# First raw-Bass version of the fused WKV plus gated-FFN layer: five engine programs, hand-placed semaphores and split-precision float32r matmuls

A Trainium2 kernel in raw Bass, reviewed for correctness before it was run.

## The reference

~~~python
import numpy as np
import jax
import jax.numpy as jnp
def _softmax(x, axis=-1):
    return jax.nn.softmax(x, axis=axis)
def _gelu(x):
    return jax.nn.gelu(x, approximate=True)
def _silu(x):
    return jax.nn.silu(x)
def _sigmoid(x):
    return jax.nn.sigmoid(x)
def _layernorm(x, axis=-1, eps=1e-05):
    m = jnp.mean(x, axis=axis, keepdims=True)
    v = jnp.var(x, axis=axis, keepdims=True)
    return (x - m) / jnp.sqrt(v + eps)
def _scatter_add(tgt, idx, src, axis=0):
    return tgt.at[idx].add(src)
def _segment_sum(src, seg, n):
    return jax.ops.segment_sum(src, seg, n)
kernel_name = 'mk_xattn_ffn_d1_seqx_r8_bc0f2d'
def setup_inputs(seed: int=0):
    np.random.seed(seed)
    _w = jnp.asarray
    def _rec_inputs():
        import jax
        import jax.numpy as jnp
        _rk = jax.random.key(seed)
        x = 0.000341 + 1 * jax.random.normal(jax.random.fold_in(_rk, 1), (16, 128, 256), jnp.float32)
        _lenS = 128 - jax.random.randint(jax.random.fold_in(_rk, 7), (16,), 0, max(1, 128 // 4) + 1, jnp.int32)
        _lenS2 = 128 - jax.random.randint(jax.random.fold_in(_rk, 8), (16,), 0, max(1, 128 // 4) + 1, jnp.int32)
        _ctx_2048P = jax.random.normal(jax.random.fold_in(_rk, 11), (16, 16, 256), jnp.float32)
        _ctx_2048c = jax.random.dirichlet(jax.random.fold_in(_rk, 511), 0.3 * jnp.ones((16,), jnp.float32), (16, 128))
        _ctx_2048t = jnp.einsum('bsk,bkd->bsd', _ctx_2048c, _ctx_2048P)
        _ctx_2048t = _ctx_2048t * jax.lax.rsqrt(jnp.mean(jnp.square(_ctx_2048t)) + 1e-12) * 0.953939
        ctx_2048 = -1.47943e-05 + 1.00017 * (_ctx_2048t + 0.3 * jax.random.normal(jax.random.fold_in(_rk, 611), (16, 128, 256), jnp.float32))
        return (x, ctx_2048)
    x, ctx_2048 = _rec_inputs()
    def _L0_xattn_setup():
        import jax, jax.numpy as jnp
        import numpy as np
        def _wkv(time_decay, time_first, k, v):
            w = -jnp.exp(time_decay)
            u = time_first
            B, T, C = k.shape
            aa = jnp.zeros((B, C), dtype=k.dtype)
            bb = jnp.zeros((B, C), dtype=k.dtype)
            pp = jnp.full((B, C), -1e+38, dtype=k.dtype)
            def step(carry, kv_t):
                aa, bb, pp = carry
                kt, vt = kv_t
                ww = u + kt
                q = jnp.maximum(pp, ww)
                e1 = jnp.exp(pp - q)
                e2 = jnp.exp(ww - q)
                y_t = (e1 * aa + e2 * vt) / (e1 * bb + e2)
                ww2 = pp + w
                q2 = jnp.maximum(ww2, kt)
                e1b = jnp.exp(ww2 - q2)
                e2b = jnp.exp(kt - q2)
                new_carry = (e1b * aa + e2b * vt, e1b * bb + e2b, q2)
                return (new_carry, y_t)
            ks = jnp.transpose(k, (1, 0, 2))
            vs = jnp.transpose(v, (1, 0, 2))
            _, ys = jax.lax.scan(step, (aa, bb, pp), (ks, vs))
            return jnp.transpose(ys, (1, 0, 2))
        key = jax.random.key(seed)
        k1, k2, k3, k4 = jax.random.split(key, 4)
        B, T, C = (8, 128, 256)
        return {'batch_size': B, 'seq_len': T, 'embedding_dim': C, 'time_decay': jax.random.normal(k1, (C,), dtype=jnp.float32), 'time_first': jax.random.normal(k2, (C,), dtype=jnp.float32), 'k': jax.random.normal(k3, (B, T, C), dtype=jnp.float32), 'v': jax.random.normal(k4, (B, T, C), dtype=jnp.float32)}
    _L0_xattn_all = _L0_xattn_setup()
    _L0_xattn_in = {k: v for k, v in _L0_xattn_all.items() if k in ('time_decay', 'time_first')}
    del _L0_xattn_all
    def _L0_ffn_setup():
        import jax, jax.numpy as jnp
        import numpy as np
        HIDDEN = 256
        INTER = 704
        B, S = (2, 256)
        def _ternary(key, shape):
            return jax.random.randint(key, shape, -1, 2).astype(jnp.float32)
        key = jax.random.key(seed)
        ks = jax.random.split(key, 7)
        x = jax.random.normal(ks[0], (B, S, HIDDEN), dtype=jnp.float32)
        gate_w = _ternary(ks[1], (INTER, HIDDEN))
        up_w = _ternary(ks[2], (INTER, HIDDEN))
        down_w = _ternary(ks[3], (HIDDEN, INTER))
        gate_s = jax.random.uniform(ks[4], (INTER,), minval=0.01, maxval=0.1, dtype=jnp.float32)
        up_s = jax.random.uniform(ks[5], (INTER,), minval=0.01, maxval=0.1, dtype=jnp.float32)
        down_s = jax.random.uniform(ks[6], (HIDDEN,), minval=0.01, maxval=0.1, dtype=jnp.float32)
        return {'x': x, 'gate_w': gate_w, 'up_w': up_w, 'down_w': down_w, 'gate_s': gate_s, 'up_s': up_s, 'down_s': down_s}
    _L0_ffn_all = _L0_ffn_setup()
    _L0_ffn_in = {k: v for k, v in _L0_ffn_all.items() if k in ('gate_w', 'up_w', 'down_w', 'gate_s', 'up_s', 'down_s')}
    del _L0_ffn_all
    return {'x': x, 'ctx_2048': ctx_2048, 'L0_xattn_time_decay': _L0_xattn_in['time_decay'], 'L0_xattn_time_first': _L0_xattn_in['time_first'], 'L0_ffn_gate_w': _L0_ffn_in['gate_w'], 'L0_ffn_up_w': _L0_ffn_in['up_w'], 'L0_ffn_down_w': _L0_ffn_in['down_w'], 'L0_ffn_gate_s': _L0_ffn_in['gate_s'], 'L0_ffn_up_s': _L0_ffn_in['up_s'], 'L0_ffn_down_s': _L0_ffn_in['down_s']}
def reference(x, ctx_2048, L0_xattn_time_decay, L0_xattn_time_first, L0_ffn_gate_w, L0_ffn_up_w, L0_ffn_down_w, L0_ffn_gate_s, L0_ffn_up_s, L0_ffn_down_s):
    import jax
    import jax.numpy as jnp
    def _L0_xattn_ref(batch_size, seq_len, embedding_dim, time_decay, time_first, k, v):
        import jax, jax.numpy as jnp
        import numpy as np
        def _wkv(time_decay, time_first, k, v):
            w = -jnp.exp(time_decay)
            u = time_first
            B, T, C = k.shape
            aa = jnp.zeros((B, C), dtype=k.dtype)
            bb = jnp.zeros((B, C), dtype=k.dtype)
            pp = jnp.full((B, C), -1e+38, dtype=k.dtype)
            def step(carry, kv_t):
                aa, bb, pp = carry
                kt, vt = kv_t
                ww = u + kt
                q = jnp.maximum(pp, ww)
                e1 = jnp.exp(pp - q)
                e2 = jnp.exp(ww - q)
                y_t = (e1 * aa + e2 * vt) / (e1 * bb + e2)
                ww2 = pp + w
                q2 = jnp.maximum(ww2, kt)
                e1b = jnp.exp(ww2 - q2)
                e2b = jnp.exp(kt - q2)
                new_carry = (e1b * aa + e2b * vt, e1b * bb + e2b, q2)
                return (new_carry, y_t)
            ks = jnp.transpose(k, (1, 0, 2))
            vs = jnp.transpose(v, (1, 0, 2))
            _, ys = jax.lax.scan(step, (aa, bb, pp), (ks, vs))
            return jnp.transpose(ys, (1, 0, 2))
        assert seq_len <= 128
        return _wkv(time_decay, time_first, k, v)
    def _L0_ffn_ref(x, gate_w, up_w, down_w, gate_s, up_s, down_s):
        import jax, jax.numpy as jnp
        import numpy as np
        HIDDEN = 256
        INTER = 704
        B, S = (2, 256)
        def _ternary(key, shape):
            return jax.random.randint(key, shape, -1, 2).astype(jnp.float32)
        b, s, h = x.shape
        xf = x.reshape(b * s, h)
        g = jnp.einsum('th,ih->ti', xf, gate_w) * gate_s
        u = jnp.einsum('th,ih->ti', xf, up_w) * up_s
        hdn = jax.nn.silu(g) * u
        out = jnp.einsum('ti,hi->th', hdn, down_w) * down_s
        return out.reshape(b, s, -1)
    x = x + _L0_xattn_ref(16, 128, 256, L0_xattn_time_decay, L0_xattn_time_first, _layernorm(x, axis=-1), ctx_2048)
    x = x + _L0_ffn_ref(_layernorm(x, axis=-1), L0_ffn_gate_w, L0_ffn_up_w, L0_ffn_down_w, L0_ffn_gate_s, L0_ffn_up_s, L0_ffn_down_s)
    return x
_drawn_inputs = setup_inputs
def setup_inputs(seed=0):
    import zlib
    import numpy as np
    out = dict(_drawn_inputs(seed))
    spreads = {}
    factors = {}
    for name, (base, spread) in spreads.items():
        noise = np.random.default_rng([zlib.crc32(name.encode()), seed]).standard_normal(out[name].shape)
        drawn = base * np.exp(spread * noise) if base else spread * noise
        out[name] = jnp.asarray(drawn.astype(out[name].dtype))
    for name, factor in factors.items():
        out[name] = (out[name] * factor).astype(out[name].dtype)
    return out
~~~

## The kernel

A first version; none has passed the check yet.

The kernel runs the whole layer in one launch. Layernorm feeds a WKV recurrence done as two `tensor_tensor_scan` calls per unit of two sequences. A second layernorm then feeds the ternary FFN, with float32r matmuls on a high and a low half of each activation. Work is software-pipelined over four groups of 512 tokens, and `PLAN` fixes the order of steps on each engine so that the FFN of one group overlaps the recurrence of later ones. Every cross-engine and same-engine dependence is carried by a counting semaphore whose target follows from the unit or chunk index.

~~~python
from contextlib import ExitStack
import concourse.bass as bass
from concourse import mybir
ALU = mybir.AluOpType
ACT = mybir.ActivationFunctionType
F32 = mybir.dt.float32
F32R = mybir.dt.float32r
I32 = mybir.dt.int32
AX_X = mybir.AxisListType.X
P = 128
B, T, C = 16, 128, 256
INTER = 704
CC = C // P
UB = 2
UT = UB * T
UNITS = B // UB
GU = 2
GT = GU * UT
GROUPS = UNITS // GU
SEG = CC * UB
PITCH = T + 1
FULL = INTER // P
REST = INTER - FULL * P
MC = FULL + 1
GUC = 2 * FULL + 1
EPS = 1e-5
F_MAX = 70.0
V_TD, V_TF, V_GS, V_US, V_DS = 0, CC, 2 * CC, 2 * CC + MC, 2 * CC + 2 * MC
V_N = V_DS + CC
assert 2 * REST == P and GT == 512
def build(nc, x_tok, x_ch, v_ch, w_gu, w_d, vecs, out_ch):
    with ExitStack() as ctx:
        def sb(name, shape, dt=F32):
            return ctx.enter_context(nc.sbuf_tensor(name, shape, dt))
        def psum(name, shape):
            return ctx.enter_context(nc.psum_tensor(name, shape, F32))
        def sem(name):
            return ctx.enter_context(nc.semaphore(name))
        xt = sb("xt", [P, B, C])
        xc = sb("xc", [P, CC, B * T])
        vc = sb("vc", [P, CC, B * T])
        wgu = sb("wgu", [P, CC * GUC * P])
        wgu_hi = sb("wgu_hi", [P, CC, GUC, P], F32R)
        wgu_lo = sb("wgu_lo", [P, CC, GUC, P], F32R)
        wd = sb("wd", [P, MC * C])
        wd_hi = sb("wd_hi", [P, MC, C], F32R)
        wd_lo = sb("wd_lo", [P, MC, C], F32R)
        vec = sb("vec", [P, V_N])
        ident = sb("ident", [P, P])
        ones = sb("ones", [P, 1])
        mhalf = sb("mhalf", [P, UB])
        decay = sb("decay", [P, SEG, PITCH])
        edc = sb("edc", [P, CC])
        dcol = sb("dcol", [P, CC])
        tfc = sb("tfc", [P, CC])
        nsc = sb("nsc", [P, CC])
        fcol = sb("fcol", [P, CC])
        wbits = sb("wbits", [P, 2], I32)
        wlow = sb("wlow", [P, 2], I32)
        wany = sb("wany", [P, 2])
        flag = sb("flag", [1, 2], I32)
        st1 = sb("st1", [P, UB, 6])
        mv1 = sb("mv1", [P, 2, UB, 2])
        ve1 = sb("ve1", [P, 2, UB])
        rs1 = sb("rs1", [P, 2, UB])
        kn = sb("kn", [P, 2, UB, C])
        ek = sb("ek", [P, 2, SEG, PITCH])
        pk = sb("pk", [P, 2, SEG, PITCH])
        sa = sb("sa", [P, SEG, PITCH])
        sbb = sb("sbb", [P, SEG, PITCH])
        num = sb("num", [P, 2, SEG, T])
        den = sb("den", [P, 2, SEG, T])
        lden = sb("lden", [P, SEG, T])
        rden = sb("rden", [P, 2, SEG, T])
        yk = sb("yk", [P, SEG, T])
        st2 = sb("st2", [P, UB, 6])
        mv2 = sb("mv2", [P, UB, 2])
        ve2 = sb("ve2", [P, UB])
        rs2 = sb("rs2", [P, UB])
        nb2 = sb("nb2", [P, UB])
        nt = sb("nt", [P, UB, C])
        xh = sb("xh", [P, 2, CC, GT], F32R)
        xl = sb("xl", [P, 2, CC, GT], F32R)
        sil = sb("sil", [P, 2, GT])
        h = sb("h", [P, 2, GT])
        hh = sb("hh", [P, FULL, GT], F32R)
        hl = sb("hl", [P, FULL, GT], F32R)
        hx = sb("hx", [P, GT], F32R)
        ps_k = psum("ps_k", [P, CC, UB, T])
        ps_x = psum("ps_x", [P, 512])
        ps_f = psum("ps_f", [P, 2, 2, GT])
        ps_d = psum("ps_d", [P, CC, GT])
        s_vec = sem("s_vec")
        s_xt = [sem(f"s_xt{g}") for g in range(GROUPS)]
        s_xc = [sem(f"s_xc{g}") for g in range(GROUPS)]
        s_vc = [sem(f"s_vc{g}") for g in range(GROUPS)]
        s_wgu, s_wd = sem("s_wgu"), sem("s_wd")
        s_out = sem("s_out")
        s_const = sem("s_const")
        s_ident = sem("s_ident")
        s_ones = sem("s_ones")
        s_zero = sem("s_zero")
        s_edc, s_dcol, s_tfc, s_f = sem("s_edc"), sem("s_dcol"), sem("s_tfc"), sem("s_f")
        s_decay = sem("s_decay")
        s_whi = sem("s_whi")
        s_wbits, s_wlow, s_wany, s_wcnt, s_flag = (sem(n) for n in ("s_wbits", "s_wlow", "s_wany", "s_wcnt", "s_flag"))
        s_wlo = sem("s_wlo")
        s_st1, s_mv1, s_ve1, s_rs1, s_kn = (sem(n) for n in ("s_st1", "s_mv1", "s_ve1", "s_rs1", "s_kn"))
        s_kT, s_ek, s_pk, s_pad = (sem(n) for n in ("s_kT", "s_ek", "s_pk", "s_pad"))
        s_sb, s_sa, s_den, s_num, s_ln, s_rd, s_yk, s_x1 = (sem(n) for n in (
            "s_sb", "s_sa", "s_den", "s_num", "s_ln", "s_rd", "s_yk", "s_x1"))
        s_x1T, s_st2, s_mv2, s_ve2, s_rs2, s_nb2, s_nt, s_nT, s_xh, s_xl = (sem(n) for n in (
            "s_x1T", "s_st2", "s_mv2", "s_ve2", "s_rs2", "s_nb2", "s_nt", "s_nT", "s_xh", "s_xl"))
        s_gu, s_sil, s_h, s_hh, s_hl, s_dn = (sem(n) for n in ("s_gu", "s_sil", "s_h", "s_hh", "s_hl", "s_dn"))
        s_fin = sem("s_fin")
        def unit_cols(u):
            return slice(u * UT, (u + 1) * UT)
        def unit_view(t, u):
            return t[:, :, unit_cols(u)].rearrange("p c (b t) -> p c b t", t=T)
        def seqs(t):
            return t.rearrange("p (c b) t -> p c b t", c=CC)
        block = ctx.enter_context(nc.Block())
        @block.sync
        def _(sp):
            def load_group(g):
                bs = slice(g * GU * UB, (g + 1) * GU * UB)
                ts = slice(g * GT, (g + 1) * GT)
                sp.dma_start(xt[:, bs, :], x_tok[bs, :, :].rearrange("b t c -> t b c")).then_inc(s_xt[g], 16)
                sp.dma_start(vc[:, :, ts], v_ch[:, ts].rearrange("(k p) n -> p k n", p=P)).then_inc(s_vc[g], 16)
                sp.dma_start(xc[:, :, ts], x_ch[:, ts].rearrange("(k p) n -> p k n", p=P)).then_inc(s_xc[g], 16)
            sp.dma_start(vec[:, :], vecs).then_inc(s_vec, 16)
            load_group(0)
            sp.dma_start(wgu[:, :], w_gu).then_inc(s_wgu, 16)
            sp.dma_start(wd[:, :], w_d).then_inc(s_wd, 16)
            for g in range(1, GROUPS):
                load_group(g)
            for g in range(GROUPS):
                for c in range(CC):
                    sp.wait_ge(s_fin, CC * g + c + 1)
                    sp.dma_start(out_ch[c * P:(c + 1) * P, g * GT:(g + 1) * GT],
                                 xc[:, c, g * GT:(g + 1) * GT]).then_inc(s_out, 16)
            sp.wait_ge(s_out, 16 * GROUPS * CC)
        @block.gpsimd
        def _(pool):
            nc.gpsimd.memset(mhalf[:, :], -0.5).then_inc(s_const, 1)
            nc.gpsimd.memset(ident[:, :], 0.0).then_inc(s_const, 1)
            pool.wait_ge(s_const, 2)
            nc.gpsimd.affine_select(out=ident[:, :], in_=ident[:, :], compare_op=ALU.not_equal, fill=1.0,
                                    base=0, pattern=[[-1, P]], channel_multiplier=1).then_inc(s_ident, 1)
            def rstd1(u):
                pool.wait_ge(s_ve1, u + 1)
                if u >= 2:
                    pool.wait_ge(s_kn, u - 1)
                nc.gpsimd.tensor_tensor(rs1[:, u % 2, :], ve1[:, u % 2, :], mhalf[:, :], ALU.pow).then_inc(s_rs1, 1)
            def weigh(u):
                pool.wait_ge(s_ek, u + 1)
                if u % GU == 0:
                    pool.wait_ge(s_vc[u // GU], 16)
                if u >= 2:
                    pool.wait_ge(s_num, u - 1)
                v = vc[:, :, unit_cols(u)].rearrange("p c (b t) -> p c b t", t=T)
                nc.gpsimd.tensor_tensor(seqs(pk[:, u % 2, :, 1:PITCH]), seqs(ek[:, u % 2, :, 1:PITCH]), v,
                                        ALU.mult).then_inc(s_pk, 1)
            def mix(u):
                pool.wait_ge(s_num, u + 1)
                pool.wait_ge(s_rd, u + 1)
                if u >= 1:
                    pool.wait_ge(s_x1, u)
                nc.gpsimd.tensor_tensor(yk[:, :, :], num[:, u % 2, :, :], rden[:, u % 2, :, :],
                                        ALU.mult).then_inc(s_yk, 1)
                if u % GU == 0:
                    pool.wait_ge(s_xc[u // GU], 16)
                pool.wait_ge(s_yk, u + 1)
                nc.gpsimd.tensor_tensor(unit_view(xc, u), unit_view(xc, u), seqs(yk[:, :, :]),
                                        ALU.add).then_inc(s_x1, 1)
            def rstd2(u):
                pool.wait_ge(s_ve2, u + 1)
                if u >= 1:
                    pool.wait_ge(s_nt, u)
                nc.gpsimd.tensor_tensor(rs2[:, :], ve2[:, :], mhalf[:, :], ALU.pow).then_inc(s_rs2, 1)
            def low(g, m):
                n = MC * g + m
                pool.wait_ge(s_hh, n + 1)
                if g >= 1:
                    pool.wait_ge(s_dn, n - MC + 1)
                nc.gpsimd.tensor_tensor(hl[:, m, :], h[:, m % 2, :], hh[:, m, :].bitcast(F32),
                                        ALU.subtract).then_inc(s_hl, 1)
            PLAN.gpsimd(rstd1=rstd1, weigh=weigh, mix=mix, rstd2=rstd2, low=low)
        @block.scalar
        def _(act):
            act.wait_ge(s_vec, 16)
            nc.scalar.activation(edc[:, :], vec[:, V_TD:V_TD + CC], ACT.Exp).then_inc(s_edc, 1)
            act.wait_ge(s_edc, 1)
            nc.scalar.activation(dcol[:, :], edc[:, :], ACT.Exp, scale=-1.0).then_inc(s_dcol, 1)
            act.wait_ge(s_tfc, 2)
            nc.scalar.activation(fcol[:, :], tfc[:, :], ACT.Exp).then_inc(s_f, 1)
            def expk(u):
                act.wait_ge(s_kT, u + 1)
                if u >= 2:
                    act.wait_ge(s_num, u - 1)
                for c in range(CC):
                    last = nc.scalar.activation(ek[:, u % 2, c * UB:(c + 1) * UB, 1:PITCH], ps_k[:, c, :, :],
                                                ACT.Exp, bias=nsc[:, c:c + 1])
                last.then_inc(s_ek, 1)
            def recip(u):
                act.wait_ge(s_den, u + 1)
                if u >= 1:
                    act.wait_ge(s_rd, u)
                nc.scalar.activation(lden[:, :, :], den[:, u % 2, :, :], ACT.Ln).then_inc(s_ln, 1)
                act.wait_ge(s_ln, u + 1)
                if u >= 2:
                    act.wait_ge(s_yk, u - 1)
                nc.scalar.activation(rden[:, u % 2, :, :], lden[:, :, :], ACT.Exp, scale=-1.0).then_inc(s_rd, 1)
            def norm2(u):
                act.wait_ge(s_nb2, u + 1)
                if u >= 1:
                    act.wait_ge(s_nT, u)
                for b in range(UB):
                    last = nc.scalar.activation(nt[:, b, :], ps_x[:, b * C:(b + 1) * C], ACT.Identity,
                                                scale=rs2[:, b:b + 1], bias=nb2[:, b:b + 1])
                last.then_inc(s_nt, 1)
            def high_n(u):
                g = u // GU
                act.wait_ge(s_nT, u + 1)
                if g >= 2:
                    act.wait_ge(s_gu, MC * (g - 1))
                o = (u % GU) * UT
                nc.scalar.activation(xh[:, g % 2, :, o:o + UT], ps_x[:, :].rearrange("p (c n) -> p c n", c=CC),
                                     ACT.Copy).then_inc(s_xh, 1)
            def silu(g, m):
                n = MC * g + m
                act.wait_ge(s_gu, n + 1)
                if n >= 2:
                    act.wait_ge(s_h, n - 1)
                if m < FULL:
                    nc.scalar.activation(sil[:, m % 2, :], ps_f[:, m % 2, 0, :], ACT.Silu,
                                         scale=vec[:, V_GS + m:V_GS + m + 1]).then_inc(s_sil, 1)
                else:
                    nc.scalar.activation(sil[REST:P, m % 2, :], ps_f[0:REST, m % 2, 0, :], ACT.Silu,
                                         scale=vec[0:REST, V_GS + m:V_GS + m + 1]).then_inc(s_sil, 1)
            def high_h(g, m):
                n = MC * g + m
                act.wait_ge(s_h, n + 1)
                if g >= 1:
                    act.wait_ge(s_dn, n - MC + 1)
                if m < FULL:
                    nc.scalar.activation(hh[:, m, :], h[:, m % 2, :], ACT.Copy).then_inc(s_hh, 1)
                else:
                    nc.scalar.activation(hx[REST:P, :], h[REST:P, m % 2, :], ACT.Copy).then_inc(s_hh, 1)
            PLAN.scalar(expk=expk, recip=recip, norm2=norm2, high_n=high_n, silu=silu, high_h=high_h)
        @block.vector
        def _(dve):
            nc.vector.memset(decay[:, :, :], 0.0).then_inc(s_zero, 1)
            nc.vector.memset(ones[:, :], 1.0).then_inc(s_ones, 1)
            dve.wait_ge(s_vec, 16)
            nc.vector.tensor_scalar(tfc[:, :], vec[:, V_TF:V_TF + CC], F_MAX, None, ALU.min).then_inc(s_tfc, 1)
            dve.wait_ge(s_tfc, 1)
            nc.vector.tensor_scalar(nsc[:, :], tfc[:, :], 0.0, -1.0, ALU.max, ALU.mult).then_inc(s_tfc, 1)
            def decay_tile():
                dve.wait_ge(s_zero, 1)
                dve.wait_ge(s_dcol, 1)
                for c in range(CC):
                    cols = decay[:, c * UB:(c + 1) * UB, 2:PITCH]
                    last = nc.vector.tensor_scalar(cols, cols, dcol[:, c:c + 1], None, ALU.add)
                last.then_inc(s_decay, 1)
            def weights_high(k):
                dve.wait_ge((s_wgu, s_wd)[k], 16)
                dst = (wgu_hi[:, :, :, :].rearrange("p c m n -> p (c m n)"), wd_hi[:, :, :].rearrange("p m n -> p (m n)"))[k]
                nc.vector.tensor_copy(dst, (wgu, wd)[k][:, :]).then_inc(s_whi, 1)
            def weights_check():
                for k, w in enumerate((wgu, wd)):
                    dve.wait_ge((s_wgu, s_wd)[k], 16)
                    nc.vector.tensor_reduce(wbits[:, k:k + 1], w[:, :].bitcast(I32), AX_X,
                                            ALU.bitwise_or).then_inc(s_wbits, 1)
                dve.wait_ge(s_wbits, 2)
                nc.vector.tensor_scalar(wlow[:, :], wbits[:, :], 0xFFF, None, ALU.bitwise_and).then_inc(s_wlow, 1)
                dve.wait_ge(s_wlow, 1)
                nc.vector.tensor_scalar(wany[:, :], wlow[:, :], 0.0, None, ALU.is_gt).then_inc(s_wany, 1)
            def stats1(u):
                if u % GU == 0:
                    dve.wait_ge(s_xt[u // GU], 16)
                if u >= 1:
                    dve.wait_ge(s_mv1, u)
                for b in range(UB):
                    last = nc.vector.bn_stats(st1[:, b, :], xt[:, u * UB + b, :])
                last.then_inc(s_st1, 1)
                dve.wait_ge(s_st1, u + 1)
                for b in range(UB):
                    last = nc.vector.bn_aggr(mv1[:, u % 2, b, :], st1[:, b, :])
                last.then_inc(s_mv1, 1)
                dve.wait_ge(s_mv1, u + 1)
                if u >= 2:
                    dve.wait_ge(s_rs1, u - 1)
                nc.vector.tensor_scalar(ve1[:, u % 2, :], mv1[:, u % 2, :, 1], EPS, None, ALU.add).then_inc(s_ve1, 1)
            def norm1(u):
                dve.wait_ge(s_rs1, u + 1)
                if u >= 2:
                    dve.wait_ge(s_kT, u - 1)
                for b in range(UB):
                    last = nc.vector.tensor_scalar(kn[:, u % 2, b, :], xt[:, u * UB + b, :], mv1[:, u % 2, b, 0:1],
                                                   rs1[:, u % 2, b:b + 1], ALU.subtract, ALU.mult)
                last.then_inc(s_kn, 1)
            def scan(u):
                s = u % 2
                dve.wait_ge(s_ek, u + 1)
                nc.vector.tensor_copy(ek[:, s, :, 0:1], ek[:, s, :, 1:2]).then_inc(s_pad, 1)
                dve.wait_ge(s_pk, u + 1)
                nc.vector.tensor_copy(pk[:, s, :, 0:1], pk[:, s, :, 1:2]).then_inc(s_pad, 1)
                if u == 0:
                    dve.wait_ge(s_decay, 1)
                else:
                    dve.wait_ge(s_num, u)
                dve.wait_ge(s_pad, 2 * u + 2)
                flat = [t.rearrange("p q t -> p (q t)") for t in (sbb[:, :, :], sa[:, :, :], decay[:, :, :],
                                                                  ek[:, s, :, :], pk[:, s, :, :])]
                nc.vector.tensor_tensor_scan(flat[0], flat[2], flat[3], 0.0, ALU.mult, ALU.add).then_inc(s_sb, 1)
                nc.vector.tensor_tensor_scan(flat[1], flat[2], flat[4], 0.0, ALU.mult, ALU.add).then_inc(s_sa, 1)
            def ratio(u):
                s = u % 2
                if u == 0:
                    dve.wait_ge(s_f, 1)
                if u >= 2:
                    dve.wait_ge(s_ln, u - 1)
                dve.wait_ge(s_sb, u + 1)
                for c in range(CC):
                    q = slice(c * UB, (c + 1) * UB)
                    last = nc.vector.scalar_tensor_tensor(den[:, s, q, :], ek[:, s, q, 1:PITCH], fcol[:, c:c + 1],
                                                          sbb[:, q, 0:T], ALU.mult, ALU.add)
                last.then_inc(s_den, 1)
                if u >= 2:
                    dve.wait_ge(s_yk, u - 1)
                dve.wait_ge(s_sa, u + 1)
                dve.wait_ge(s_den, u + 1)
                for c in range(CC):
                    q = slice(c * UB, (c + 1) * UB)
                    last = nc.vector.scalar_tensor_tensor(num[:, s, q, :], pk[:, s, q, 1:PITCH], fcol[:, c:c + 1],
                                                          sa[:, q, 0:T], ALU.mult, ALU.add)
                last.then_inc(s_num, 1)
            def stats2(u):
                dve.wait_ge(s_x1T, u + 1)
                if u >= 1:
                    dve.wait_ge(s_mv2, u)
                for b in range(UB):
                    last = nc.vector.bn_stats(st2[:, b, :], ps_x[:, b * C:(b + 1) * C])
                last.then_inc(s_st2, 1)
                dve.wait_ge(s_st2, u + 1)
                if u >= 1:
                    dve.wait_ge(s_nb2, u)
                for b in range(UB):
                    last = nc.vector.bn_aggr(mv2[:, b, :], st2[:, b, :])
                last.then_inc(s_mv2, 1)
                dve.wait_ge(s_mv2, u + 1)
                if u >= 1:
                    dve.wait_ge(s_rs2, u)
                nc.vector.tensor_scalar(ve2[:, :], mv2[:, :, 1], EPS, None, ALU.add).then_inc(s_ve2, 1)
            def bias2(u):
                dve.wait_ge(s_rs2, u + 1)
                if u >= 1:
                    dve.wait_ge(s_nt, u)
                nc.vector.scalar_tensor_tensor(nb2[:, :], mv2[:, :, 0], -1.0, rs2[:, :], ALU.mult,
                                               ALU.mult).then_inc(s_nb2, 1)
            def low_n(u):
                g = u // GU
                dve.wait_ge(s_xh, u + 1)
                if g >= 2:
                    dve.wait_ge(s_gu, MC * (g - 1))
                o = (u % GU) * UT
                nc.vector.tensor_tensor(xl[:, g % 2, :, o:o + UT], ps_x[:, :].rearrange("p (c n) -> p c n", c=CC),
                                        xh[:, g % 2, :, o:o + UT].bitcast(F32), ALU.subtract).then_inc(s_xl, 1)
            def gated(g, m):
                n = MC * g + m
                dve.wait_ge(s_sil, n + 1)
                if n >= 2:
                    dve.wait_ge(s_hh, n - 1)
                    if (n - 2) % MC < FULL:
                        dve.wait_ge(s_hl, (n - 2) // MC * MC + (n - 2) % MC + 1)
                r = slice(0, P) if m < FULL else slice(REST, P)
                part = 1 if m < FULL else 0
                nc.vector.scalar_tensor_tensor(h[r, m % 2, :], ps_f[r, m % 2, part, :], vec[r, V_US + m:V_US + m + 1],
                                               sil[r, m % 2, :], ALU.mult, ALU.mult).then_inc(s_h, 1)
            def low_rest(g):
                n = MC * g + FULL
                dve.wait_ge(s_hh, n + 1)
                if g >= 1:
                    dve.wait_ge(s_dn, n - MC + 1)
                nc.vector.tensor_tensor(hx[0:REST, :], h[REST:P, FULL % 2, :], hx[REST:P, :].bitcast(F32),
                                        ALU.subtract).then_inc(s_hl, 1)
            def finish(g):
                dve.wait_ge(s_dn, MC * (g + 1))
                dve.wait_ge(s_x1, GU * (g + 1))
                ts = slice(g * GT, (g + 1) * GT)
                for c in range(CC):
                    nc.vector.scalar_tensor_tensor(xc[:, c, ts], ps_d[:, c, :], vec[:, V_DS + c:V_DS + c + 1],
                                                   xc[:, c, ts], ALU.mult, ALU.add).then_inc(s_fin, 1)
            PLAN.vector(decay_tile=decay_tile, weights_high=weights_high, weights_check=weights_check, stats1=stats1,
                        norm1=norm1, scan=scan, ratio=ratio, stats2=stats2, bias2=bias2, low_n=low_n, gated=gated,
                        low_rest=low_rest, finish=finish)
        @block.tensor
        def _(pe):
            def k_T(u):
                pe.wait_ge(s_kn, u + 1)
                if u == 0:
                    pe.wait_ge(s_ident, 1)
                else:
                    pe.wait_ge(s_ek, u)
                for b in range(UB):
                    for c in range(CC):
                        last = nc.tensor.transpose(ps_k[:, c, b, :], kn[:, u % 2, b, c * P:(c + 1) * P], ident[:, :])
                last.then_inc(s_kT, 1)
            def x1_T(u):
                pe.wait_ge(s_x1, u + 1)
                if u >= 1:
                    pe.wait_ge(s_xl, u)
                for b in range(UB):
                    for c in range(CC):
                        t0 = u * UT + b * T
                        last = nc.tensor.transpose(ps_x[:, b * C + c * P:b * C + (c + 1) * P], xc[:, c, t0:t0 + T],
                                                   ident[:, :])
                last.then_inc(s_x1T, 1)
            def n_T(u):
                pe.wait_ge(s_nt, u + 1)
                for b in range(UB):
                    for c in range(CC):
                        last = nc.tensor.transpose(ps_x[:, c * UT + b * T:c * UT + (b + 1) * T],
                                                   nt[:, b, c * P:(c + 1) * P], ident[:, :])
                last.then_inc(s_nT, 1)
            def gate_up(g, m, weights):
                n = MC * g + m
                if m == 0:
                    pe.wait_ge(s_xl, GU * (g + 1))
                if n >= 2:
                    pe.wait_ge(s_h, n - 1)
                for part, tile in (((0, m), (1, FULL + m)) if m < FULL else ((0, 2 * FULL),)):
                    todo = [(w, c, x) for w in weights for c in range(CC) for x in (xh, xl)]
                    for i, (w, c, x) in enumerate(todo):
                        last = nc.tensor.matmul(ps_f[:, m % 2, part, :], w[0][:, c, tile, :], x[:, g % 2, c, :],
                                                start=i == 0, stop=i == len(todo) - 1)
                last.then_inc(s_gu, 1)
            def down(g, m, weights):
                n = MC * g + m
                if m == 0 and g >= 1:
                    pe.wait_ge(s_fin, CC * g)
                pe.wait_ge(s_hl, n + 1)
                for c in range(CC):
                    todo = [(w, a) for w in weights for a in ((hh[:, m, :], hl[:, m, :]) if m < FULL else (hx[:, :],))]
                    for i, (w, a) in enumerate(todo):
                        last = nc.tensor.matmul(ps_d[:, c, :], w[1][:, m, c * P:(c + 1) * P], a,
                                                start=m == 0 and i == 0, stop=m == MC - 1 and i == len(todo) - 1)
                last.then_inc(s_dn, 1)
            PLAN.tensor(pe, nc, s_whi, k_T=k_T, x1_T=x1_T, n_T=n_T, gate_up=gate_up, down=down,
                        high=[(wgu_hi, wd_hi)], both=[(wgu_hi, wd_hi), (wgu_lo, wd_lo)])
class PLAN:
    @staticmethod
    def units(g):
        return [GU * g + i for i in range(GU)] if 0 <= g < GROUPS else [None] * GU
    @staticmethod
    def gpsimd(rstd1, weigh, mix, rstd2, low):
        def on(f, *a):
            if a[0] is not None:
                f(*a)
        rstd1(0)
        rstd1(1)
        for g in range(-2, GROUPS):
            r0, r1 = PLAN.units(g + 2)
            l0, l1 = PLAN.units(g + 1)
            n0, n1 = PLAN.units(g + 3)
            ff = g if g >= 0 else None
            on(mix, l0)
            on(weigh, r0)
            on(mix, l1)
            on(weigh, r1)
            if ff is not None:
                low(g, 0)
            on(rstd2, l0)
            if ff is not None:
                low(g, 1)
                low(g, 2)
            on(rstd2, l1)
            if ff is not None:
                low(g, 3)
            on(rstd1, n0)
            if ff is not None:
                low(g, 4)
            on(rstd1, n1)
    @staticmethod
    def scalar(expk, recip, norm2, high_n, silu, high_h):
        def on(f, *a):
            if a[0] is not None:
                f(*a)
        for g in range(-2, GROUPS):
            r0, r1 = PLAN.units(g + 2)
            l0, l1 = PLAN.units(g + 1)
            on(expk, r0)
            on(recip, l0)
            on(expk, r1)
            on(recip, l1)
            ff = g >= 0
            if ff:
                silu(g, 0)
                silu(g, 1)
                high_h(g, 0)
            on(norm2, l0)
            if ff:
                silu(g, 2)
                high_h(g, 1)
            on(high_n, l0)
            if ff:
                silu(g, 3)
                high_h(g, 2)
            on(norm2, l1)
            if ff:
                silu(g, 4)
                high_h(g, 3)
            on(high_n, l1)
            if ff:
                silu(g, 5)
                high_h(g, 4)
                high_h(g, 5)
    @staticmethod
    def vector(decay_tile, weights_high, weights_check, stats1, norm1, scan, ratio, stats2, bias2, low_n, gated,
               low_rest, finish):
        def on(f, *a):
            if a[0] is not None:
                f(*a)
        stats1(0)
        stats1(1)
        norm1(0)
        norm1(1)
        decay_tile()
        for g in range(-2, GROUPS):
            r0, r1 = PLAN.units(g + 2)
            l0, l1 = PLAN.units(g + 1)
            n0, n1 = PLAN.units(g + 3)
            ff = g >= 0
            if ff:
                gated(g, 0)
            on(scan, r0)
            if ff:
                gated(g, 1)
            on(ratio, r0)
            on(stats2, l0)
            on(scan, r1)
            on(bias2, l0)
            if ff:
                gated(g, 2)
            on(ratio, r1)
            on(low_n, l0)
            if ff:
                gated(g, 3)
            on(stats2, l1)
            on(stats1, n0)
            on(bias2, l1)
            on(stats1, n1)
            if ff:
                gated(g, 4)
            if g == -2:
                weights_high(0)
                weights_high(1)
            on(norm1, n0)
            on(low_n, l1)
            on(norm1, n1)
            if ff:
                gated(g, 5)
                low_rest(g)
                finish(g)
    @staticmethod
    def tensor(pe, nc, s_whi, k_T, x1_T, n_T, gate_up, down, high, both):
        def on(f, *a):
            if a[0] is not None:
                f(*a)
        k_T(0)
        for g in range(-2, GROUPS):
            r0, r1 = PLAN.units(g + 2)
            l0, l1 = PLAN.units(g + 1)
            n0, n1 = PLAN.units(g + 3)
            ff = g >= 0
            on(k_T, r1)
            if g == 0:
                pe.wait_ge(s_whi, 2)
            if ff:
                gate_up(g, 0, high)
                gate_up(g, 1, high)
            on(x1_T, l0)
            if ff:
                gate_up(g, 2, high)
                down(g, 0, high)
            on(n_T, l0)
            if ff:
                gate_up(g, 3, high)
                down(g, 1, high)
            on(x1_T, l1)
            if ff:
                gate_up(g, 4, high)
                down(g, 2, high)
            on(n_T, l1)
            if ff:
                gate_up(g, 5, high)
                down(g, 3, high)
                down(g, 4, high)
            on(k_T, n0)
            if ff:
                down(g, 5, high)
def kernel(x, ctx_2048, L0_xattn_time_decay, L0_xattn_time_first, L0_ffn_gate_w, L0_ffn_up_w, L0_ffn_down_w,
           L0_ffn_gate_s, L0_ffn_up_s, L0_ffn_down_s):
    import numpy as np
    import concourse.bacc as bacc
    from concourse.bass_utils import run_bass_kernel_spmd
    x, v = np.asarray(x), np.asarray(ctx_2048)
    cut = FULL * P
    def tiles(w, n):
        return w.reshape(n, P, -1).transpose(1, 0, 2)
    gT, uT = np.asarray(L0_ffn_gate_w).T, np.asarray(L0_ffn_up_w).T
    gu = np.concatenate([gT[:, :cut], uT[:, :cut], gT[:, cut:], uT[:, cut:]], axis=1)
    dT = np.asarray(L0_ffn_down_w).T
    dT = np.concatenate([dT[:cut], dT[cut:], dT[cut:]], axis=0)
    gs, us = np.asarray(L0_ffn_gate_s), np.asarray(L0_ffn_up_s)
    cols = [np.asarray(L0_xattn_time_decay), np.asarray(L0_xattn_time_first), np.concatenate([gs, gs[cut:]]),
            np.concatenate([us, us[cut:]]), np.asarray(L0_ffn_down_s)]
    arrays = {
        "x_tok": x,
        "x_ch": x.reshape(B * T, C).T,
        "v_ch": v.reshape(B * T, C).T,
        "w_gu": tiles(gu, CC).reshape(P, CC * GUC * P),
        "w_d": tiles(dT, MC).reshape(P, MC * C),
        "vecs": np.concatenate([a.reshape(-1, P) for a in cols], axis=0).T,
    }
    arrays = {k: np.ascontiguousarray(a) for k, a in arrays.items()}
    nc = bacc.Bacc("TRN2", target_bir_lowering=False, num_devices=1)
    args = [nc.dram_tensor(k, a.shape, F32, kind="ExternalInput").ap() for k, a in arrays.items()]
    out = nc.dram_tensor("out_ch", (C, B * T), F32, kind="ExternalOutput").ap()
    build(nc, *args, out)
    r = run_bass_kernel_spmd(nc, [arrays], core_ids=[0])
    return np.ascontiguousarray(r.results[0]["out_ch"].T).reshape(B, T, C)
~~~

## The check

The check is the build for the chip, then a run in the instruction-level simulator with its race detector on. The run must end, and the outputs must be finite and agree with the reference within bounds. The ways it can end:

A. it passes
B. a data race: two accesses to the same memory (SBUF, PSUM or DRAM) that nothing orders, a PSUM bank conflict among them
C. a semaphore race: a wait that different increments can meet, or an increment or clear that is not ordered with a wait and can change what the wait sees
D. deadlock or hang: instructions wait on each other for ever, whether the build finds the cycle, the simulator stops, or the run times out
E. NaN or inf turns up in an output or on the way
F. wrong values: finite, but they differ from the reference by more than the check allows
G. a read of memory that was never written or still holds another tile's data, or an access out of bounds
H. the build refuses the kernel: no space, an operand or instruction that the hardware rules do not allow, or a check of the builder such as low-precision accumulation
I. the chip stops the program with an error

## The review, before the run

**Semaphore with two producers (`s_hl`).** Most semaphores have one incrementing engine, or one DMA each, so a count names a definite instruction. `s_out` collects eight DMAs but is waited on only at its total, 16·4·2 = 128. `s_hl` differs: Pool's `low(g, m)` raises it for m = 0..4, and DVE's `low_rest(g)` raises it for the sixth chunk. PE's `down` waits `pe.wait_ge(s_hl, n + 1)`, assuming increments arrive in chunk order.

- `low(g+1, 0)` cannot overtake `low_rest(g)`. It needs `high_h(g+1, 0)`, which needs `gated(g+1, 0)`, which DVE issues after `low_rest(g)`. Safe.
- `low_rest(g)` against `low(g, 4)`: `low_rest` waits only for `s_hh >= 6g+6` and, for g ≥ 1, `s_dn >= 6g`. The step before it, `gated(g, 5)`, waits for `s_hl >= 6g+4`, which is `low(g, 3)`. Neither waits for `low(g, 4)`.
- At g = 0 an order exists by accident. Pool runs `rstd1(7)` after `low(0, 4)`, and DVE's `norm1(7)` waits for it before `low_rest(0)`.
- At g = 1, 2, 3, `PLAN.units(g + 3)` is `[None, None]`, so that link is gone. ACT issues `high_h(g, 4)` and `high_h(g, 5)` back to back. The first releases Pool's 512-element two-input subtract, about 1.1 µs at 2.6 cycles per element. The second releases DVE's shorter one roughly 0.6 µs later. They finish close together with no edge between them.

With g = 1, `down(1, 4)` waits for `s_hl >= 11`. The count is 10 after `low(1, 3)`, and either `low(1, 4)` or `low_rest(1)` can make it 11. In the second case PE reads `hl[:, 4, :]` while Pool is still writing it. The next wait, `>= 12`, needs both, so only this one is ambiguous. This place deserves the least trust.

**Other buffers, found ordered.**
- `ek`/`pk`: `expk(u)` and `weigh(u)` wait `s_num >= u-1`, after all readers of that slot. DVE writes pad column 0 while Pool reads columns 1..128; the bytes are disjoint.
- `sa`/`sbb`: `scan(u)` waits `s_num >= u`. `den` waits on `s_ln`, `num` and `rden` on `s_yk`, `lden` on `s_rd`, `yk` on `s_x1`.
- `kn`, `ve1`, `mv1`, `st1`: slot reuse is covered by `s_kT`, `s_rs1`, `s_st1`, `s_mv1`.
- `ps_x` (one bank): x1 transpose, stats2, norm2, n transpose, high_n, low_n form one chain through `s_nb2`, `s_nt`, `s_xh`, `s_xl`. ACT and DVE never read it together.
- `ps_f`: MC = 6 is even, so n%2 = m%2, and `s_h >= n-1` frees the slot. The last chunk's ACT and DVE reads are ordered by `s_sil`.
- `ps_d`: `s_fin` guards restart, and each c has its own bank.
- `xh`/`xl`: reuse waits `s_gu >= MC*(g-1)`. `hh`/`hx`: reuse waits `s_dn`.

**Deadlock.** Walking `PLAN` over g = -2..3 on all engines finds a producer issued before each blocked wait.

**Space.** SBUF is about 182 KiB per partition, under the usable 208 KiB. PSUM is 1+1+4+2 = 8 banks exactly.

**Layout.** Tile 10 holds gate rest on partitions 0..63 and up rest on 64..127, matching `sil[REST:P]` and `gated`. `dT` repeats its last 64 rows, so `hx` low and high halves meet the same weights. `vec` has 18 columns, as indexed.

**Numerics.** Decay is zero at positions 0 and 1 of each segment. The pad makes t = 0 give exactly v0, and later positions reproduce the recurrence. The denominator is positive, so Ln then Exp is finite. Ternary weights are exact in float32r, so the unused `wgu_lo` and `wd_lo` do no harm.

**Build risk.** Pool `ALU.pow`, Silu with a pointer scale, and partition-shifted outputs at 0/64 look acceptable, though not proven from the code.

Chances: A 9%, B 10%, C 68%, D 2%, E 1%, F 3%, G 1%, H 5%, I 1%.
Forecast: C.

## The result

The version failed with a semaphore race.

~~~text
SemaphoreRace: PE (I-1301) waits for semaphore $163 s_hl >= 11, which can be met by Pool (I-219) (incremented it to 11) and also by DVE (I-936) (incremented it to 12): on hardware the wait may pass after either.
~~~

## The repair

A later version passed the same check. Against the failing version:

~~~diff
--- before.py
+++ after.py
@@ -112,6 +112,7 @@
         s_x1T, s_st2, s_mv2, s_ve2, s_rs2, s_nb2, s_nt, s_nT, s_xh, s_xl = (sem(n) for n in (
             "s_x1T", "s_st2", "s_mv2", "s_ve2", "s_rs2", "s_nb2", "s_nt", "s_nT", "s_xh", "s_xl"))
         s_gu, s_sil, s_h, s_hh, s_hl, s_dn = (sem(n) for n in ("s_gu", "s_sil", "s_h", "s_hh", "s_hl", "s_dn"))
+        s_hx = sem("s_hx")
         s_fin = sem("s_fin")
         def unit_cols(u):
             return slice(u * UT, (u + 1) * UT)
@@ -373,7 +374,7 @@
                 if n >= 2:
                     dve.wait_ge(s_hh, n - 1)
                     if (n - 2) % MC < FULL:
-                        dve.wait_ge(s_hl, (n - 2) // MC * MC + (n - 2) % MC + 1)
+                        dve.wait_ge(s_hl, (n - 2) // MC * FULL + (n - 2) % MC + 1)
                 r = slice(0, P) if m < FULL else slice(REST, P)
                 part = 1 if m < FULL else 0
                 nc.vector.scalar_tensor_tensor(h[r, m % 2, :], ps_f[r, m % 2, part, :], vec[r, V_US + m:V_US + m + 1],
@@ -384,7 +385,7 @@
                 if g >= 1:
                     dve.wait_ge(s_dn, n - MC + 1)
                 nc.vector.tensor_tensor(hx[0:REST, :], h[REST:P, FULL % 2, :], hx[REST:P, :].bitcast(F32),
-                                        ALU.subtract).then_inc(s_hl, 1)
+                                        ALU.subtract).then_inc(s_hx, 1)
             def finish(g):
                 dve.wait_ge(s_dn, MC * (g + 1))
                 dve.wait_ge(s_x1, GU * (g + 1))
@@ -440,7 +441,10 @@
                 n = MC * g + m
                 if m == 0 and g >= 1:
                     pe.wait_ge(s_fin, CC * g)
-                pe.wait_ge(s_hl, n + 1)
+                if m < FULL:
+                    pe.wait_ge(s_hl, FULL * g + m + 1)
+                else:
+                    pe.wait_ge(s_hx, g + 1)
                 for c in range(CC):
                     todo = [(w, a) for w in weights for a in ((hh[:, m, :], hl[:, m, :]) if m < FULL else (hx[:, :],))]
                     for i, (w, a) in enumerate(todo):
~~~

## Which parts matter

Each of these was run through the same check:

- only the part of the repair at lines 115 to 115 (from `s_fin = sem("s_fin")`) of the failing version: failed with a semaphore race, as before
- only the part of the repair at lines 376 to 376 (from `dve.wait_ge(s_hl, (n - 2) // MC * MC + (n - 2) % MC + 1)`) of the failing version: failed with a data race ("RaceCondition: Single-core race (core 0) / WRITE(h) without proper synchronization with prior op READ(h) which is Pool instruction #48, but this WRITE is only synchronized with Pool instructions through #47. / Prior Instruction I-207 :  PL TensorTensor wait:S[s_dn]>=2 out=[dt.float32r@hl_set+512:[[2560, 128], [1, 512]]] in=[dt.float32@h_set+512:[[1024, 128], [1, 512]], dt.float32@hh_set+512:[[2560, 128], [1, 512]]] op=AluOpType.subtract  update:S[s_hl]++1")
- the repair without its part at lines 376 to 376 (from `dve.wait_ge(s_hl, (n - 2) // MC * MC + (n - 2) % MC + 1)`) of the failing version: deadlocked ("DeadlockException: Deadlock detected! / simulate(): machine quiescent with 22 timeline(s) still parked — deadlock: /   core 0 I-1334: parked on DeviceAcquire { device: Engine { engine: PE, component: WAIT_STAGE }, role: OTHER, parts: DeviceParts { mask: 65535, mode: 0 } }")
- the repair without its part at lines 387 to 387 (from `ALU.subtract).then_inc(s_hl, 1)`) of the failing version: deadlocked ("DeadlockException: Deadlock detected! / simulate(): machine quiescent with 9 timeline(s) still parked — deadlock: /   core 0 I-1198: parked on DeviceAcquire { device: Engine { engine: PE, component: WAIT_STAGE }, role: OTHER, parts: DeviceParts { mask: 65535, mode: 0 } }")
- the repair without its part at lines 443 to 443 (from `pe.wait_ge(s_hl, n + 1)`) of the failing version: deadlocked ("DeadlockException: Deadlock detected! / simulate(): machine quiescent with 9 timeline(s) still parked — deadlock: /   core 0 I-1198: parked on DeviceAcquire { device: Engine { engine: PE, component: WAIT_STAGE }, role: OTHER, parts: DeviceParts { mask: 65535, mode: 0 } }")

## Why

**The fault.** Two engines raise `s_hl`, and a wait that needs a particular one of them can be met by either.

- Pool's `low(g, m)` ends in `.then_inc(s_hl, 1)` for m = 0..4.
- DVE's `low_rest(g)` ends in `ALU.subtract).then_inc(s_hl, 1)` for the sixth chunk.
- PE's `down(g, m)` waits `pe.wait_ge(s_hl, n + 1)` with n = 6g + m, so it takes the increments to arrive in chunk order.

The message names `s_hl >= 11`, so n = 10, which is `down(1, 4)`. Group 0 leaves the count at 6, and `low(1, 0)` to `low(1, 3)` bring it to 10. The eleventh increment should be `low(1, 4)`, the writer of `hl[:, 4, :]`.

Nothing orders that step before `low_rest(1)`. `low_rest(1)` waits only for `s_hh >= 12` and `s_dn >= 6`. Ahead of it on DVE, `gated(1, 5)` waits for `s_hl >= 10`, which is `low(1, 3)`. In the simulated run Pool came first ("incremented it to 11") and DVE second ("to 12"). The reverse order is equally allowed.

At g = 0 the wait for 5 has the same form but was not reported. There Pool runs `rstd1(7)` after `low(0, 4)`, and DVE's `norm1(7)` waits for it before `low_rest(0)`. From g = 1 `PLAN.units(g + 3)` is `[None, None]` and that link is gone. By the code, the waits for 17 and 23 are open too. The message printed shows only 11.

**The repair.** Each producer gets its own semaphore.

- `low_rest` raises `s_hx`, so `s_hl` is raised by Pool alone, five times per group.
- `down` waits `FULL * g + m + 1` on `s_hl` for m < 5, which only `low(g, m)` reaches. For m = 5 it waits `g + 1` on `s_hx`.
- `gated` counts `FULL` per group instead of `MC`.

This cures the fault. PE now really waits for the writer of the chunk it reads.

**What the part runs show.** The line that declares `s_hx` changes no order by itself: alone, it failed as before. The other three lines stand or fall together.

- Without the `low_rest` line nothing raises `s_hx`, so `down(0, 5)` never passes.
- Without the `down` lines, `down(0, 5)` waits for `s_hl >= 6` after only five increments. The sixth would be `low(1, 0)`. It needs `high_h(1, 0)`, hence `gated(1, 0)`, which DVE issues after `finish(0)`, and that waits for `s_dn >= 6` from `down(0, 5)` itself. Both of these runs name I-1198 on PE, which fits one common place.
- Without the `gated` line, `gated(2, 0)` waits for 6 + 4 + 1 = 11 while group 1 ends at 10. The eleventh is `low(2, 0)`, which needs `high_h(2, 0)`, which needs `gated(2, 0)`.
- The `gated` line alone makes the target too low while six increments per group still arrive. The race names a Pool read with `s_dn>=2` and `hl_set+512`, which is `low(1, 1)`. The next write of that `h` slot is `gated(1, 3)`. It then waits for 5 + 1 + 1 = 7, but `low(1, 1)` is the eighth increment.

No run omitted only the declaration. Keeping one semaphore and adding a wait for `s_hl >= MC * g + FULL` to `low_rest` should also order the two increments (not run).

## On a chip

It could do harm: if `low_rest(1)` finished first, PE could read `hl[:, 4, :]` while Pool was still writing it, or could still find group 0's low half there, giving a small wrong correction and no error. This rests on the code and on the Trainium skill's "The Big Picture" page, where engines run in parallel and meet only through semaphores. How often the order would flip on a chip is not shown.

## The review in hindsight

The review was right. The deciding step was to list which engines raise each semaphore, find `s_hl` with two, and look for an edge from `low(g, 4)` to `low_rest(g)` group by group. It named `down(1, 4)`, the value 11 and both producers. It also explained why group 0 is closed by `rstd1(7)` and `norm1(7)`, which fits the tool not reporting the wait for 5.

One gap: "so only this one is ambiguous" compares PE's waits. DVE's `gated(g+1, 0)` waits for 6g + 5 on the same semaphore, and, taken alone, either of the two increments could bring the count there. It does no damage, because `finish(g)` stands before it and waits for `s_dn >= 6(g+1)`. That in turn needs `down(g, 5)`, which needs both increments. The review should have closed that wait by name. The repair has to touch that line as well, and leaving it out deadlocked.

## What to carry to other kernels

For each semaphore, list every engine, and every DMA in flight, that raises it. If there are two or more, check each wait: where different sets of increments could reach its target, look for an ordering edge between them, or for one that puts all of them before the wait. Check that edge on every trip, since one that comes from unrelated pipelined work can vanish in the last trips, as `rstd1`/`norm1` did here after group 0. When a semaphore is split, recompute every wait on it in the same change: leaving out one of three parts of this repair gave a deadlock, and one part by itself gave a data race.
